# A change to a kernel

A Trainium2 kernel in raw Bass. Each change is traced through the code before it is run; then its result is given, and at the end why.

## The kernel

This version passes the check below. Parts that the changes do not touch are left out, as marked.

~~~python
from contextlib import ExitStack
import concourse.bass as bass
from concourse import mybir
F32 = mybir.dt.float32
BF16 = mybir.dt.bfloat16
ACT = mybir.ActivationFunctionType
ALU = mybir.AluOpType
AX = mybir.AxisListType
P = 128
NB = 8
L = 512
D = 128
NT = L // P
DI = 256
NH = DI // P
NS = 16
KC = 4
NE = 8
NODES = 6
HU = 8
GH = 4
COL = 32
RING = 4
EPS_LN = 1e-5
# ... lines 25 to 31 stand in the diff
WN = WA + 2 * P + 1
def need(e, sem, value):
    if isinstance(value, int) and value <= 0:
        return
    e.wait_ge(sem, value)
def build(nc, a):
    f = lambda name, shape: nc.dram_tensor(name, shape, F32).ap()
    w_d = f("w_d", (NODES, P, WN))
    dB_d = f("dB_d", (NB, NS, 2, L))
    hs_d = f("hs_d", (NB, NS, L))
    x2T_d, x2_d, x3_d = f("x2T_d", (NB, P, L)), f("x2_d", (NB, P, NT * D)), f("x3_d", (NB, P, NT * D))
    nodes_d = f("nodes_d", ((NODES + 1) * NB, P, L))
    with ExitStack() as ctx:
        def sb(name, shape, dt=F32):
            return ctx.enter_context(nc.sbuf_tensor(name, shape, dt))
        def sem(name):
            return ctx.enter_context(nc.semaphore(name))
        bank_x = ctx.enter_context(nc.psum_tensor("bank_x", [P, 2, 1024], F32))
        bank_s = ctx.enter_context(nc.psum_tensor("bank_s", [P, 2, 512], F32))
        bank_o = ctx.enter_context(nc.psum_tensor("bank_o", [P, 512], F32))
        bank_m = ctx.enter_context(nc.psum_tensor("bank_m", [P, 512], F32))
        ident = sb("ident", [P, P])
        identb = sb("identb", [P, P], BF16)
        half = sb("half", [P, NT])
        eps_ln, eps_node = sb("eps_ln", [P, NT]), sb("eps_node", [P, NT])
# ... lines 57 to 64 left out
        woh = sb("woh", [P, NH, D])
        bmt = sb("bmt", [P, NH, NS])
        cmt = sb("cmt", [NS, DI])
        mean_w = sb("mean_w", [P, NS])
        rw = sb("rw", [P, NE])
        rb = sb("rb", [P, NE])
        rank = sb("rank", [P, NE])
        xw = sb("xw", [P, NE * D])
        xb = sb("xb", [NE, D])
        wc = sb("wc", [P, 3, P])
        lngb = sb("lngb", [P, 2, D])
        big = sb("big", [P, 30 * 1024])
        xs_all = big[:, 0:8192]
# ... lines 78 to 83 stand in the diff
        o = [0]
        def cut(n):
            o[0] += n
            return at[:, o[0] - n:o[0]]
        st_qk = [cut(WA + 2 * L) for _ in range(2)]
        st_v = [cut(P + L) for _ in range(2)]
        st_o = [cut(P + 2)[:, 0:P + 1] for _ in range(2)]
        q_sb = [cut(L) for _ in range(RING)]
        qf, kf = cut(L), cut(L)
        qp = cut(3 * L // 2).bitcast(BF16).rearrange("p (t n) -> p t n", t=3)
        kp_ = cut(3 * L // 2).bitcast(BF16).rearrange("p (t n) -> p t n", t=3)
        ot_sb = cut(L)
        assert o[0] <= 15 * 1024, o
        atb = big[:, 24576:30720]
        o2 = [0]
# ... lines 99 to 105 stand in the diff
        x2s = cut2(L)
        x3s = cut2(L)
        nm = cut2(32).rearrange("p (g n) -> p g n", g=2)
        mr = cut2(16)
        mp = cut2(24).bitcast(BF16)
        mT = cut2(64).bitcast(BF16)
# ... lines 112 to 125 left out
        xt = cutw(L).rearrange("p (t d) -> p t d", t=NT)
        hn = cutw(L)
        hT = cutw(L)
        cbuf = cutw(NH * (L + KC)).rearrange("p (h n) -> p h n", h=NH)
        tg = cutw(NH * L).rearrange("p (h n) -> p h n", h=NH)
        yh = cutw(NH * L).rearrange("p (h n) -> p h n", h=NH)
# ... lines 132 to 136 left out
        hsb = cutw(L)[0:NS, :]
        x2w, x2Tw, esum = cutw(L), cutw(L), cutw(L)
        lg = cutw(NT * NE).rearrange("p (t e) -> p t e", t=NT)
        lge = cutw(NT * NE).rearrange("p (t e) -> p t e", t=NT)
        lgm = cutw(NT * NE).rearrange("p (t e) -> p t e", t=NT)
# ... lines 142 to 145 left out
        mgT = cutw(L)[0:NE, :]
        sta = cutw(NT * 6).rearrange("p (t s) -> p t s", t=NT)
        mva = cutw(NT * 2).rearrange("p (t s) -> p t s", t=NT)
        mvb = cutw(NT * 2).rearrange("p (t s) -> p t s", t=NT)
        rsa, rsa0, rsb, rsb0 = cutw(NT), cutw(NT), cutw(NT), cutw(NT)
        scaled = [x.rearrange("p h n -> p (h n)").rearrange("p (e d) -> p e d", e=NE) for x in (ab, rl)]
        pk_sb = at[:, 0:NODES * PKC].rearrange("p (c n) -> p c n", c=NODES)
        po_sb = at[:, NODES * PKC:NODES * (PKC + WN)].rearrange("p (c n) -> p c n", c=NODES)
# ... lines 154 to 157 left out
        sec = lambda t, h: t[:, h * 512:(h + 1) * 512]
        s_w = sem("weights_in")
        s_id = sem("identity_ready")
        s_c = sem("constants_ready")
# ... lines 162 to 164 left out
        S = {}
        credit = []
        def now(e, name, b, n=1, k=None):
            e.wait_ge(S[name], n * b + (n if k is None else k) + 1)
        def before(e, name, b, n=1):
            e.wait_ge(S[name], n * b + 1)
# ... lines 171 to 192 left out
        kc, kn = Kind(), Kind()
        kc.node, kc.hd, kc.terms, kc.loads_qk, kc.loads_v = False, 8, TERMS_8, 1, 1
        kn.node, kn.hd, kn.terms, kn.loads_qk, kn.loads_v = True, 16, TERMS_16, 3, 2
# ... lines 196 to 200 left out
        def at_(c, q, r):
            x = Kind()
            x.q, x.r = q + r // RING, r % RING
            x.u = RING * x.q + x.r
            if isinstance(q, int):
                if not 0 <= x.u < U:
                    return None
                c = kc if x.u < UC else kn
            x.c, x.un = c, x.u - UC
            x.b = 2 * x.q + x.r // 2
            x.half = x.r % 2
            x.turn = x.q - QC * c.node
            return x
        def only(x, node):
            return x if x is not None and x.c.node == node else None
# ... lines 216 to 245 left out
        def staged(e, body, depth):
            for b in range(depth - 1):
                body(b)
            with e.Fori(depth - 1, NB) as it:
                body(it)
            for b in range(NB, NB + depth - 1):
                body(b)
        def batch(b):
            return not isinstance(b, int) or 0 <= b < NB
        @block.sync
        def _(sp):
# ... lines 257 to 264 left out
            def row(t, i):
                return t[bass.ds(i, 1)].rearrange("o p n -> (o p) n")
            def when(*waits):
                for x, v in waits:
                    need(sp, x, v)
                    if not isinstance(v, int):
                        sp.sem_inc(passed, 1)
            def tokens(t, i):
                return t[bass.ds(i, 1)].rearrange("o (t p) d -> p (o t) d", p=P)
            def body(b):
                if batch(b):
                    when((S["a_hn"], b + 1))
                    sp.dma_start(xt, tokens(a["x"], b)).then_inc(S["a_x"], 16)
                if isinstance(b, int) and b == 0:
                    weights(first_weights, s_w)
                if isinstance(b, int) and b == 1:
                    weights(other_weights, s_w2)
                    sp.dma_start(pk_sb, a["pk"].rearrange("c p n -> p c n")).then_inc(S["p_in"], 16)
                b = b - 3
                if batch(b):
                    when((S["a_mb_ev"], b + 2))
                    for t, first in ((0, COL), (1, 0)):
                        sp.dma_start(dB_d[bass.ds(b, 1)][:, :, t, :].rearrange("o n l -> (o n) l"),
                                     dbx[first:first + NS, :]).then_inc(S["a_dB_out"], 16)
            staged(sp, body, 4)
            sp.wait_ge(S["a_dB_out"], 32 * NB + 1)
            sp.dma_start(db, dB_d.rearrange("b n t l -> (b n) t l")).then_inc(S["r_in"], 16)
# ... lines 292 to 316 stand in the diff
                t, done = st_qk[x.half], S[f"c_qk{x.half}"]
                when((S["c_kh_ps"], x.u - 1), *[(S["c_qh_ps"], x.un - 1)] * x.c.node)
                if x.c.node:
                    when((S["c_store"], 16 * (x.un + 1)))
                    sp.dma_start(t[:, 0:WA], row(w_d, x.un // NB)[:, 0:WA]).then_inc(done, 16)
                    sp.dma_start(t[:, WA:WA + L], row(nodes_d, x.un)).then_inc(done, 16)
                    sp.dma_start(t[:, WA + L:WA + 2 * L], row(nodes_d, (x.un // 40) * NB + x.un % NB)).then_inc(done, 16)
                else:
                    sp.dma_start(t[:, WA:WA + L], row(x2T_d, x.u // 2)).then_inc(done, 16)
            def load_v(x):
                if x is None:
                    return
                t, done = st_v[x.half], S[f"c_v{x.half}"]
                when((S["c_v_ev"], x.u - 1))
                if x.c.node:
                    when((S["c_store"], 16 * (x.un + 1)))
                    sp.dma_start(t[:, 0:P], row(w_d, x.un // NB)[:, WA:WA + P]).then_inc(done, 16)
                    sp.dma_start(t[:, P:P + L], row(nodes_d, ((x.un // NB + 1) // 2) * NB + x.un % NB)).then_inc(done, 16)
                else:
                    sp.dma_start(t[:, P:P + L], row(x2T_d, x.u // 2)).then_inc(done, 16)
            def load_o(x):
# ... lines 338 to 341 left out
                sp.dma_start(st_o[x.half], row(w_d, x.un // NB)[:, WA + P:WN]).then_inc(S[f"c_o{x.half}"], 16)
            def stack(x):
                if x is None:
                    return
                n = x.c.np_
                done = S[f"c_stk{x.r}"]
                k_parts, q_parts = (kp_, qp) if x.c.node else (kp_[0:n], kp_[n:2 * n])
                when((S["c_ex"], 16 * (x.u - RING + 1)), (S["c_sp"], 2 * x.u + 1))
                for i, (_, part) in enumerate(x.c.terms):
                    sp.dma_start(kst[i * x.c.hd:(i + 1) * x.c.hd, x.r, :, :], k_parts[0:n, part, :]).then_inc(done, 16)
                when((S["c_sp"], 2 * x.u + 2))
                for i, (part, _) in enumerate(x.c.terms):
                    sp.dma_start(qst[i * x.c.hd:(i + 1) * x.c.hd, x.r, :, :], q_parts[0:n, part, :]).then_inc(done, 16)
            def store(x):
# ... lines 356 to 359 left out
                sp.dma_start(row(nodes_d, x.un + NB), no_sb).then_inc(S["c_store"], 16)
            def store_x3(x):
# ... lines 362 to 365 left out
                sp.dma_start(row(nodes_d, x.b), no_sb).then_inc(S["c_store"], 16)
                sp.dma_start(row(x3_d, x.b), x3s).then_inc(S["c_x3out"], 16)
            def load_x2(x):
                x = only(x, False)
                if x is None or not x.half:
# ... lines 371 to 380 stand in the diff
            load_qk(at_(kc, 0, 3))
            stack(at_(kc, 0, 2))
            def body(c, q, r):
                load_qk(at_(c, q, r + 4))
                load_v(at_(c, q, r + 2))
                load_x2(at_(c, q, r))
                store(at_(c, q, r - 1))
                load_o(at_(c, q, r + 1))
                stack(at_(c, q, r + 3))
                store_x3(at_(c, q, r - 1))
            units(sp, body)
            store(at_(kn, QU - 1, RING - 1))
            sp.wait_ge(S["c_store"], 16 * (NB + NODES * NB))
            sp.wait_ge(S["c_x3out"], 16 * NB)
            def body(b):
                if batch(b):
                    when((S["f_tT_ps"], b + 1))
                    sp.dma_start(no_sb, row(nodes_d, b + NODES * NB)).then_inc(S["f_n_in"], 16)
                b = b - 1
                if batch(b):
                    when((S["f_z"], b + 1))
                    sp.dma_start(x2s, row(x3_d, b)).then_inc(S["f_x3_in"], 16)
                b = b - 1
                if batch(b):
                    when((S["f_y"], b + 2))
                    sp.dma_start(tokens(a["out"], b), x3s.rearrange("p (t d) -> p t d", t=NT)).then_inc(S["f_out"], 16)
            staged(sp, body, 3)
            sp.wait_ge(S["f_out"], 16 * NB + 1)
        @block.gpsimd
        def _(pool):
            for x in credit:
                pool.sem_inc(x, 1)
            pool.memset(ident[:, :], 0.0).then_inc(s_id, 1)
            pool.memset(identb[:, :], 0.0).then_inc(s_id, 1)
            pool.memset(half[:, :], -0.5).then_inc(s_c, 1)
            pool.memset(eps_ln[:, :], EPS_LN).then_inc(s_c, 1)
            pool.memset(eps_node[:, :], EPS_NODE).then_inc(s_c, 1)
            pool.memset(mean_w[:, :], 1.0 / DI).then_inc(s_c, 1)
# ... lines 419 to 429 stand in the diff
                pool.wait_ge(*link)
# ... lines 431 to 451 stand in the diff
                pool.tensor_tensor(src, src, dst[:, 0, :], ALU.subtract).then_inc(S["c_pool"], 1)
                need(pool, S["c_pool"], base + 2)
                pool.sem_inc(passed, 1)
                pool.tensor_copy(dst[:, 1, :], src).then_inc(S["c_pool"], 1)
                need(pool, S["c_pool"], base + 3)
                pool.tensor_tensor(dst[:, 2, :], src, dst[:, 1, :], ALU.subtract).then_inc(done, n)
            def split(x):
                if x is None:
                    return
                base = 3 * UC + 6 * x.un if x.c.node else 3 * x.u
                before_ = at_(x.c, x.q, x.r - 1)
                if before_ is not None:
                    need(pool, S[f"c_stk{before_.r}"], stacked(before_))
                need(pool, S["c_kf_ev"], x.u + 1)
                pool.sem_inc(passed, 1)
                in_parts(kf, kp_, base, S["c_sp"], 1 if x.c.node else 2)
                if x.c.node:
                    need(pool, S["c_qf_ev"], x.un + 1)
                    pool.sem_inc(passed, 1)
                    in_parts(qf, qp, base + 3, S["c_sp"], 1)
            def residual_rstd(x):
                x = only(x, False)
# ... lines 474 to 480 stand in the diff
                residual_rstd(at_(c, q, r - 1))
                split(at_(c, q, r + 3))
            units(pool, body)
            def body(b):
                if batch(b - 1):
                    rstd(mv2, rs20, rs2, eps_ln[:, :], (S["f_mv2"], b + 1), (S["f_rs2_link"], b + 1), S["f_rs2"])
                if batch(b):
                    rstd(mv, rs0, rs, eps_node[:, :], (S["f_mv"], b + 2), (S["f_rs_link"], b + 2), S["f_rs"])
            staged(pool, body, 2)
# ... lines 490 to 495 stand in the diff
            def body(b):
                b0, b1, b2 = b, b - 1, b - 2
                if batch(b2):
                    now(act, "a_z_ev", b2, NH)
# ... lines 500 to 502 left out
                    act.activation(ab, ab, ACT.Exp, scale=-1.0).then_inc(S["a_ab"], 1)
                    now(act, "a_ab", b2, 2)
                    act.activation(ab, ab, ACT.Ln, bias=1.0).then_inc(S["a_ln"], 1)
                if batch(b0):
                    now(act, "a_hT_ps", b0)
                    before(act, "a_win_ps", b0)
                    act.activation(hT, bank_m[:, :], ACT.Identity, bias=gb[:, 1:2], scale=gb[:, 0:1]).then_inc(S["a_hT_ev"], 1)
                if batch(b1):
                    now(act, "a_yh", b1)
                    now(act, "a_g_ev", b1)
                    act.activation(tg, yh, ACT.Tanh).then_inc(S["a_th"], 1)
                if batch(b0):
                    now(act, "a_win_ps", b0)
                    before(act, "a_yh", b0)
                    act.activation(cbuf[:, :, KC:KC + L], bx0.rearrange("p (h n) -> p h n", h=NH), ACT.Copy).then_inc(S["a_xs_ev"], 1)
                    before(act, "a_xs", b0)
                    act.activation(tg, bx1.rearrange("p (h n) -> p h n", h=NH), ACT.Tanh, scale=0.5).then_inc(S["a_tg"], 1)
                if batch(b2):
                    now(act, "a_mb_ps", b2)
                    before(act, "a_dB_out", b2, 32)
                    act.activation(dbx[0:NS, :], bank_o[0:NS, :], ACT.Copy)
                    act.activation(dbx[COL:COL + NS, :], bank_o[COL:COL + NS, :], ACT.Copy).then_inc(S["a_mb_ev"], 1)
            staged(act, body, 3)
# ... lines 526 to 531 stand in the diff
                for e_ in range(NE):
                    i = act.activation(scaled[t % 2][:, e_, :], bank_x[:, t % 2, e_ * D:(e_ + 1) * D], ACT.Identity, scale=lgm[:, t, e_:e_ + 1])
                i.then_inc(S["b_sc"], 1)
            def body(b):
                b1, b2 = b - 1, b - 2
                if batch(b1):
                    now(act, "b_xT_ps", b1)
                    before(act, "b_e_ps", b1, NT)
                    act.activation(hT, bank_m[:, :], ACT.Copy).then_inc(S["b_xT_ev"], 1)
# ... lines 541 to 549 left out
                    act.activation(mgT, bank_m[0:NE, :], ACT.Copy).then_inc(S["b_mgT_ev"], 1)
                    for t in range(1, NT):
                        scale(b1, t)
                if batch(b2):
# ... lines 554 to 630 stand in the diff
            ev_kh(at_(kc, 0, 2))
            def body(c, q, r):
                x, last, ahead = at_(c, q, r), at_(c, q, r - 1), at_(c, q, r + 3)
                for k in range(2):
# ... lines 635 to 658 left out
            with act.Fori(0, NB) as b:
                now(act, "f_tT_ps", b)
                before(act, "f_nm", b)
                act.activation(ctxT, bank_m[:, :], ACT.Copy).then_inc(S["f_tT_ev"], 1)
        @block.tensor
        def _(pe):
# ... lines 665 to 667 left out
            def body(b):
                b0, b1, b2 = b, b - 1, b - 2
# ... lines 670 to 699 left out
            pe.wait_ge(S["a_g_ev"], NB + 1)
            pe.wait_ge(S["a_z_ev"], NH * NB + 1)
            for c in range(NODES):
# ... lines 703 to 705 left out
                mm = pe.matmul(bank_s[:, 0, NODES + c:NODES + c + 1], wv(c, "Wv"), vec(c, 2), start=True, stop=True)
            mm.then_inc(S["p_mm"], 1)
            pe.wait_ge(S["p_ev"], 1)
            pe.wait_ge(S["a_mb_ev"], NB + 1)
# ... lines 710 to 772 stand in the diff
                    need(pe, *reader[0])
                reader[0] = (sem_, value)
            def proj_q(x):
                x = only(x, True)
# ... lines 777 to 781 left out
                pe.matmul(bank_m[:, :], t[:, 0:P], t[:, WA:WA + L], start=True, stop=True).then_inc(S["c_qT_ps"], 1)
            def proj_kh(x):
                if x is None:
                    return
                t = st_qk[x.half]
                need(pe, S[f"c_qk{x.half}"], loaded(x, kn.loads_qk))
                misc(S["c_kf_ev"], x.u + 1)
                w, src = (t[:, 2 * P:3 * P], t[:, WA + L:WA + 2 * L]) if x.c.node else (wc[:, x.half, :], t[:, WA:WA + L])
                pe.matmul(bank_m[:, :], w, src, start=True, stop=True).then_inc(S["c_kh_ps"], 1)
            def proj_qh(x):
# ... lines 792 to 796 left out
                pe.matmul(bank_m[:, :], st_qk[x.half][:, P:2 * P], q_sb[x.r], start=True, stop=True).then_inc(S["c_qh_ps"], 1)
            def value(x):
# ... lines 799 to 806 left out
                mm.then_inc(S["c_v_ps"], 1)
# ... lines 808 to 817 left out
            def maxima(x, k):
                if x is None:
                    return
                G = 2 * x.u + k
                need(pe, S["c_nm_ok"], G + 1)
                misc(S["c_mT_ev"], G + 1)
                pe.matmul(bank_m[0:48, 0:P], mp[:, 0:48], identb[:, :], start=True, stop=True).then_inc(S["c_mT_ps"], 1)
            def scoresT(x, k, i):
                G = 2 * x.u + k
                kp, h = i // GH, GH * k + i % GH
# ... lines 828 to 834 left out
                mm.then_inc(S["c_st_ps"], 1)
            def output(x, k, kp, step, steps):
                if x is None or not 0 <= step < steps:
                    return
                G = 2 * x.u + k
# ... lines 840 to 849 left out
                if step == steps - 1:
                    mm.then_inc(S["c_pv_ps"], 1)
            def turn(x, k):
                if x is None:
                    return
                G = 2 * x.u + k
# ... lines 856 to 859 left out
                mm.then_inc(S["c_ot_ps"], 1)
            def turn_ctx(x):
# ... lines 862 to 868 left out
                mm.then_inc(S["c_cT_ps"], 1)
            def out_proj(x):
# ... lines 871 to 876 left out
                pe.matmul(bank_m[:, :], st_o[x.half][:, 0:P], ctxT, start=True, stop=True).then_inc(S["c_wo_ps"], 1)
            def turn_x3(x):
                x = only(x, False)
                if x is None or not x.half:
                    return
                need(pe, S["c_x3"], x.b + 1)
                misc(S["c_x3T_ev"], x.b + 1)
# ... lines 884 to 892 stand in the diff
                scores(at_(kc, 0, 0), 0, n)
            maxima(at_(kc, 0, 0), 0)
            for n in range(12):
                scores(at_(kc, 0, 0), 1, n)
# ... lines 897 to 942 left out
            with pe.Fori(0, NB) as b:
                now(pe, "f_n_in", b, 16)
                before(pe, "f_tT_ev", b)
                for t in range(NT):
                    mm = pe.transpose(bank_m[:, t * P:(t + 1) * P], no_sb[:, t * P:(t + 1) * P], ident[:, :])
                mm.then_inc(S["f_tT_ps"], 1)
# ... lines 949 to 955 stand in the diff
                for t in range(NT):
                    dve.bn_stats(st_[:, t, :], src[:, t * D:(t + 1) * D]).then_inc(link, 1)
                need(dve, link, base + NT)
# ... lines 959 to 975 left out
                    return self.per * self.b + 1 + self.n
                def wait(self, back=0):
                    dve.wait_ge(self.sem, self.base() - back)
# ... lines 979 to 985 stand in the diff
                    now(dve, "a_x", b0, 16)
                    before(dve, "a_hn", b0)
                    stats(xtf, sta, mva, S["a_link"], NT * b0 + 1, S["a_mv"])
# ... lines 989 to 1002 left out
                if batch(b1):
                    now(dve, "a_th", b1)
                    now(dve, "a_yh", b1)
                    dve.scalar_tensor_tensor(halves(xs_all, b1), flat(tg), 1.0, flat(yh), ALU.add, ALU.mult).then_inc(S["a_xs"], 1)
# ... lines 1007 to 1009 left out
                if batch(b1):
                    now(dve, "a_z_ps", b1)
                    before(dve, "a_mb_ps", b1)
                    for h in range(NH):
                        dve.tensor_scalar(rl[:, h, :], bank_s[:, h, :], cv[:, h, KC + 2:KC + 3], None, ALU.add).then_inc(S["a_z_ev"], 1)
# ... lines 1015 to 1030 left out
            dve.tensor_tensor(hT, db[:, 1, :], db[:, 0, :], ALU.mult).then_inc(S["r_bx"], 1)
            dve.wait_ge(S["r_dA"], 1)
            dve.wait_ge(S["r_bx"], 1)
            dve.tensor_tensor_scan(hs, hn, hT, 0.0, ALU.mult, ALU.add).then_inc(S["r_hs"], 1)
# ... lines 1035 to 1046 left out
            i.then_inc(S["p_ev"], 1)
            dve.wait_ge(S["p_mm"], 2)
            dve.tensor_copy(po_sb[:, :, WN - 1], bank_o[:, 0:NODES]).then_inc(S["p_ev"], 1)
            def body(b):
                b0, b1, b2 = b, b - 1, b - 2
# ... lines 1052 to 1073 left out
                    dve.tensor_tensor(flat(yh), flat(yh), halves(sg_all, b0), ALU.mult).then_inc(S["b_y"], 1)
# ... lines 1075 to 1082 left out
                    dve.tensor_tensor(lgm, lgm, mx.unsqueeze(2).broadcast_to([P, NT, NE]), ALU.mult).then_inc(S["b_mg"], 1)
# ... lines 1084 to 1088 left out
                if batch(b0):
# ... lines 1090 to 1094 left out
                    stats(tg[:, 0, :], sta, mva, A.sem, A.base(), S["b_mv"])
                if batch(b1):
# ... lines 1097 to 1100 left out
                    dve.tensor_tensor(tg[:, 1, :], bank_s[:, 0, :], hn, ALU.add).then_inc(S["b_acc"], 1)
# ... lines 1102 to 1106 left out
                if batch(b1):
# ... lines 1108 to 1113 left out
                    stats(tg[:, 1, :], sta, mvb, B.sem, B.base(), S["b_mv2"])
# ... lines 1115 to 1118 left out
            def reduce(x, k, n):
# ... lines 1120 to 1122 left out
                dve.tensor_reduce(nm[:, k, n:n + 1], bank_s[:, n % 2, :], AX.X, ALU.max, negate=True).then_inc(S["c_red"], 1)
            def parts(x, k, step):
                if x is None:
                    return
                G = 2 * x.u + k
# ... lines 1128 to 1140 left out
            def divide(x, k, step):
                if x is None:
                    return
                G = 2 * x.u + k
                w = GH * x.c.hd
                if step == 0:
                    need(dve, S["c_ot_ps"], G + 1)
                    dve.reciprocal(rec, o4[:, :, :, x.c.hd]).then_inc(S["c_sum"], 1)
# ... lines 1149 to 1154 left out
                dve.tensor_tensor(dst.rearrange("p t (h m) -> p t h m", h=GH), o4[:, :, :, 0:x.c.hd],
                                  rec.unsqueeze(3).broadcast_to([P, NT, GH, x.c.hd]), ALU.mult).then_inc(S["c_ot_ev"], 1)
            def node_out(x):
# ... lines 1158 to 1162 left out
                dve.scalar_tensor_tensor(no_sb, bank_m[:, :], st_o[x.half][:, P:P + 1], q_sb[x.r], ALU.add, ALU.add).then_inc(S["c_wo_ev"], 1)
            def residual(x, step):
# ... lines 1165 to 1172 left out
                    need(dve, S["c_xlink"], (NT + 1) * x.b + 1)
                    stats(ctx_sb, stt, mv, S["c_xlink"], (NT + 1) * x.b + 1, S["c_mv"])
                if step == 2:
                    need(dve, S["c_rs"], x.b + 1)
# ... lines 1177 to 1183 stand in the diff
                parts(at_(kc, 0, 0), 0, step)
            for n in range(12):
                reduce(at_(kc, 0, 0), 1, n)
            def body(c, q, r):
                x, last = at_(c, q, r), at_(c, q, r - 1)
                for k in range(2):
                    for i in range(8):
                        for j, group in enumerate(led(c, q, r, k, i)):
                            if i == paced(x, 4, 6):
                                divide(*((last, 1) if k == 0 else (x, 0)), j)
                            reduce(*group)
                            if i in (2, 3):
                                parts(*led_group(c, q, r, k), 2 * (i - 2) + j)
                        if (k, i) == (0, paced(x, 5, 7)):
                            residual(last, 0)
                        if (k, i) == (1, 0):
                            residual(last, 1)
                            node_out(last)
                        if (k, i) == (1, 3):
                            residual(last, 2)
# ... lines 1204 to 1210 left out
            def body(b):
                b0, b1, b2 = b, b - 1, b - 2
# ... lines 1213 to 1275 left out
~~~

## The check

Each version is built for the chip and then run in the instruction-level simulator with its race detector on. The run must end, and the outputs must be finite and agree with the reference within bounds. A version can fail by a data race, a semaphore race, a deadlock, NaN or inf, wrong values, a read of memory that it has not written, or a refusal by the build. The simulator fills memory that was never written with NaN and refuses most reads of bytes that still belong to an earlier tile.

## Change 1, to the kernel above

~~~diff
--- before.py
+++ after.py
@@ -25,7 +25,7 @@
 EPS_NODE = 1e-6
 TERMS_16 = [(0, 0), (0, 1), (0, 2), (1, 0), (1, 1), (2, 0)]
 TERMS_8 = [(a, b) for a in range(3) for b in range(3)]
-ROWS_TOP = 128
+TWO_ONES = 1.00193786621093750
 PK = ["WeQ", "WqP", "WeKT", "WkP", "WeVT", "Wv", "Wo"]
 PKC = len(PK) * P + 3 + 4
 WA = 3 * P + 2
@@ -78,6 +78,7 @@
         sg_all = big[:, 8192:16384]
         qst = big[:, 0:8192].bitcast(BF16).rearrange("p (u h n) -> p u h n", u=RING, h=HU)
         kst = big[:, 8192:16384].bitcast(BF16).rearrange("p (u h n) -> p u h n", u=RING, h=HU)
+        kst_f = big[:, 8192:16384].rearrange("p (u n) -> p u n", u=RING)
         PT = big[:, 16384:24576].rearrange("p (k h c n) -> p k h c n", k=2, h=GH, c=2)
         wk = big[:, 16384:30720]
         at = sb("at", [P, 15 * 1024])
@@ -99,7 +100,8 @@
         def cut2(n):
             o2[0] += n
             return atb[:, o2[0] - n:o2[0]]
-        vaug = [cut2(NT * HU * COL).rearrange("p (c h m) -> p c h m", c=NT, h=HU) for _ in range(2)]
+        vaug = [at[:, o_ * 1024:(o_ + 1) * 1024].rearrange("p (c h m) -> p c h m", c=NT, h=HU) for o_ in (10, 11)]
+        assert NT * HU * COL == 1024 and max(o[0], NODES * (PKC + WN + 1)) <= 10 * 1024
         ctx_sb = cut2(L)
         ctxT = cut2(L)
         no_sb = cut2(L)
@@ -292,25 +294,6 @@
             sp.wait_ge(S["r_hs"], 1)
             sp.dma_start(hs_d.rearrange("b n l -> (b n) l"), hs).then_inc(S["r_out"], 16)
             sp.wait_ge(S["r_out"], 16)
-            def body(b):
-                if batch(b):
-                    when((S["b_mv"], b + 1), (S["b_c_ps"], 2 * b + 1))
-                    sp.dma_start(xt, tokens(a["x"], b)).then_inc(S["b_x"], 16)
-                    sp.dma_start(hsb, row(hs_d, b)).then_inc(S["b_hs"], 16)
-                if isinstance(b, int) and b == 0:
-                    sp.wait_ge(S["p_ev"], 2)
-                    sp.dma_start(w_d.rearrange("c p n -> p c n"), po_sb).then_inc(S["p_out"], 16)
-                b = b - 2
-                if batch(b):
-                    when((S["b_x2"], b + 2))
-                    sp.dma_start(row(x2_d, b), x2w).then_inc(S["b_out"], 16)
-                    when((S["b_x2T_ev"], b + 2))
-                    sp.dma_start(row(x2T_d, b), x2Tw).then_inc(S["b_outT"], 16)
-            staged(sp, body, 3)
-            sp.wait_ge(S["b_out"], 16 * NB + 1)
-            sp.wait_ge(S["b_outT"], 16 * NB + 1)
-            sp.wait_ge(S["p_out"], 16)
-            sp.wait_ge(S["c_ones"], 3)
             def load_qk(x):
                 if x is None:
                     return
@@ -371,10 +354,32 @@
                     return
                 when((S["c_x3"], x.b))
                 sp.dma_start(x2s, row(x2_d, x.b)).then_inc(S["c_x2in"], 16)
-            load_qk(at_(kc, 0, 0))
-            load_qk(at_(kc, 0, 1))
-            load_v(at_(kc, 0, 0))
-            stack(at_(kc, 0, 0))
+            def body(b):
+                if batch(b):
+                    when((S["b_mv"], b + 1), (S["b_c_ps"], 2 * b + 1))
+                    sp.dma_start(xt, tokens(a["x"], b)).then_inc(S["b_x"], 16)
+                    sp.dma_start(hsb, row(hs_d, b)).then_inc(S["b_hs"], 16)
+                if isinstance(b, int) and b == 0:
+                    sp.wait_ge(S["p_ev"], 2)
+                    sp.dma_start(w_d.rearrange("c p n -> p c n"), po_sb).then_inc(S["p_out"], 16)
+                if isinstance(b, int) and b == NB:
+                    sp.wait_ge(S["b_outT"], 16 * (NB - 2) + 1)
+                    sp.wait_ge(S["p_out"], 16)
+                    load_qk(at_(kc, 0, 0))
+                    load_qk(at_(kc, 0, 1))
+                    load_v(at_(kc, 0, 0))
+                if isinstance(b, int) and b == NB + 1:
+                    sp.wait_ge(S["c_ones"], RING)
+                    stack(at_(kc, 0, 0))
+                b = b - 2
+                if batch(b):
+                    when((S["b_x2"], b + 2))
+                    sp.dma_start(row(x2_d, b), x2w).then_inc(S["b_out"], 16)
+                    when((S["b_x2T_ev"], b + 2))
+                    sp.dma_start(row(x2T_d, b), x2Tw).then_inc(S["b_outT"], 16)
+            staged(sp, body, 3)
+            sp.wait_ge(S["b_out"], 16 * NB + 1)
+            sp.wait_ge(S["b_outT"], 16 * NB + 1)
             load_v(at_(kc, 0, 1))
             load_qk(at_(kc, 0, 2))
             stack(at_(kc, 0, 1))
@@ -419,11 +424,13 @@
             pool.memset(cbuf[:, :, 0:KC], 0.0).then_inc(s_c, 1)
             for e_ in range(NE):
                 pool.memset(rank[:, e_:e_ + 1], float(NE - e_)).then_inc(s_c, 1)
+            for j in range(2):
+                pool.memset(vaug[j], 1.0).then_inc(s_c, 1)
             pool.wait_ge(s_id, 2)
             for m in (ident, identb):
                 pool.affine_select(out=m[:, :], in_=m[:, :], compare_op=ALU.not_equal, fill=1.0, base=0,
                                    pattern=[[-1, P]], channel_multiplier=1).then_inc(s_id, 1)
-            pool.wait_ge(s_c, 5 + NE)
+            pool.wait_ge(s_c, 7 + NE)
             def rstd(mv_, t0, t1, eps, ready, link, done):
                 pool.wait_ge(*ready)
                 pool.tensor_tensor(t0, mv_[:, :, 1], eps, ALU.add).then_inc(link[0], 1)
@@ -431,21 +438,6 @@
                 pool.tensor_tensor(t1, t0, half[:, :], ALU.pow).then_inc(done, 1)
             with pool.Fori(0, NB) as b:
                 rstd(mva, rsa0, rsa, eps_ln[:, :], (S["a_mv"], b + 2), (S["a_rs_link"], b + 2), S["a_rs"])
-            def body(b):
-                if batch(b):
-                    rstd(mva, rsa0, rsa, eps_ln[:, :], (S["b_mv"], b + 2), (S["b_rs_link"], b + 2), S["b_rs"])
-                b = b - 1
-                if batch(b):
-                    rstd(mvb, rsb0, rsb, eps_ln[:, :], (S["b_mv2"], b + 2), (S["b_rs2_link"], b + 2), S["b_rs2"])
-            staged(pool, body, 2)
-            pool.wait_ge(S["b_x2T_ev"], NB + 1)
-            pool.wait_ge(S["b_out"], 16 * NB + 1)
-            pool.wait_ge(S["b_outT"], 16 * NB + 1)
-            pool.memset(kst[64:P, :, :, :], 1.0).then_inc(S["c_ones"], 1)
-            for j in range(2):
-                pool.wait_ge(S["c_ones"], j + 1)
-                pool.memset(vaug[j], 1.0).then_inc(S["c_ones"], 1)
-            pool.wait_ge(S["c_ones"], 3)
             def in_parts(src, dst, base, done, n):
                 pool.tensor_copy(dst[:, 0, :], src).then_inc(S["c_pool"], 1)
                 need(pool, S["c_pool"], base + 1)
@@ -474,7 +466,20 @@
                 if x is None or not x.half:
                     return
                 rstd(mv, rs0, rs, eps_ln[:, :], (S["c_mv"], x.b + 1), (S["c_plink"], x.b + 1), S["c_rs"])
-            split(at_(kc, 0, 0))
+            def body(b):
+                if batch(b):
+                    rstd(mva, rsa0, rsa, eps_ln[:, :], (S["b_mv"], b + 2), (S["b_rs_link"], b + 2), S["b_rs"])
+                if isinstance(b, int) and b == NB:
+                    pool.wait_ge(S["b_y"], NB + 1)
+                    pool.wait_ge(S["b_rs2"], NB)
+                    for r in range(RING):
+                        pool.memset(kst_f[64:P, r, :], TWO_ONES).then_inc(S["c_ones"], 1)
+                        pool.wait_ge(S["c_ones"], r + 1)
+                    split(at_(kc, 0, 0))
+                b = b - 1
+                if batch(b):
+                    rstd(mvb, rsb0, rsb, eps_ln[:, :], (S["b_mv2"], b + 2), (S["b_rs2_link"], b + 2), S["b_rs2"])
+            staged(pool, body, 2)
             split(at_(kc, 0, 1))
             split(at_(kc, 0, 2))
             def body(c, q, r):
@@ -490,6 +495,7 @@
         @block.scalar
         def _(act):
             act.wait_ge(s_w, 16 * N_W)
+            act.wait_ge(s_c, 7 + NE)
             act.activation(aneg[:, 0:1], alog[:, :], ACT.Exp).then_inc(S["r_A"], 1)
             act.wait_ge(S["r_A"], 1)
             act.activation(aneg[:, 1:2], aneg[:, 0:1], ACT.Copy, scale=-1.0).then_inc(S["r_A"], 1)
@@ -526,6 +532,75 @@
             act.wait_ge(S["r_in"], 16)
             act.wait_ge(S["r_A"], 2)
             act.activation(hn, db[:, 0, :], ACT.Exp, scale=aneg[:, 1:2]).then_inc(S["r_dA"], 1)
+            def ev_qT(x):
+                x = only(x, True)
+                if x is None:
+                    return
+                need(act, S["c_qT_ps"], x.un + 1)
+                need(act, S["c_wo_ev"], x.un - RING + 1)
+                act.activation(q_sb[x.r], bank_m[:, :], ACT.Identity, bias=st_qk[x.half][:, 3 * P:3 * P + 1]).then_inc(S["c_q_ev"], 1)
+            def ev_kh(x):
+                if x is None:
+                    return
+                need(act, S["c_kh_ps"], x.u + 1)
+                if x.c.node:
+                    need(act, S["c_sp"], 2 * x.u - 1)
+                    act.activation(kf, bank_m[:, :], ACT.Identity, bias=st_qk[x.half][:, 3 * P + 1:WA]).then_inc(S["c_kf_ev"], 1)
+                else:
+                    need(act, S["c_sp"], 2 * x.u)
+                    act.activation(kf, bank_m[:, :], ACT.Copy).then_inc(S["c_kf_ev"], 1)
+            def ev_qh(x):
+                x = only(x, True)
+                if x is None:
+                    return
+                need(act, S["c_qh_ps"], x.un + 1)
+                need(act, S["c_sp"], 2 * x.u)
+                act.activation(qf, bank_m[:, :], ACT.Copy).then_inc(S["c_qf_ev"], 1)
+            def ev_v(x):
+                if x is None:
+                    return
+                need(act, S["c_v_ps"], x.u + 1)
+                need(act, S["c_pv_ps"], 4 * (x.u - 2) + 4)
+                act.activation(vaug[x.half][:, :, :, 0:x.c.hd],
+                               bank_m[:, 0:NT * x.c.np_].rearrange("p (k h m) -> p k h m", k=NT, h=HU), ACT.Copy).then_inc(S["c_v_ev"], 1)
+            def ev_m(x, k):
+                if x is None:
+                    return
+                G = 2 * x.u + k
+                need(act, S["c_mT_ps"], G + 1)
+                need(act, S["c_m_dma"], 16 * G)
+                act.activation(mT[0:48, :], bank_m[0:48, 0:P], ACT.Copy).then_inc(S["c_mT_ev"], 1)
+                need(act, S["c_mT_ev"], G + 1)
+                act.dma_start(qst[x.c.R:x.c.R3, x.r, GH * k:GH * k + GH, :], mT[0:48, :]).then_inc(S["c_m_dma"], 16)
+            def ev_pv(x, k):
+                if x is None:
+                    return
+                G = 2 * x.u + k
+                need(act, S["c_pv_ps"], 2 * G + 2)
+                need(act, S["c_ot_ps"], G)
+                act.activation(ot_sb, bank_o[:, :], ACT.Copy).then_inc(S["c_pv_ev"], 1)
+            def ev_cT(x):
+                x = only(x, True)
+                if x is None:
+                    return
+                need(act, S["c_cT_ps"], x.un + 1)
+                need(act, S["c_wo_ps"], x.un)
+                act.activation(ctxT, bank_m[:, :], ACT.Copy).then_inc(S["c_cT_ev"], 1)
+            def ev_x3T(x):
+                x = only(x, False)
+                if x is None or not x.half:
+                    return
+                need(act, S["c_x3T_ps"], x.b + 1)
+                need(act, S["c_store"], 16 * x.b)
+                act.activation(no_sb, bank_m[:, :], ACT.Copy).then_inc(S["c_x3T_ev"], 1)
+            def exp(x, k, i):
+                G = 2 * x.u + k
+                kp, h = i // GH, i % GH
+                need(act, S["c_st_ps"], 8 * G + i + 1)
+                if h == 0:
+                    need(act, S["c_pv_ps"], 2 * (G - 1) + kp + 1)
+                act.activation(PT[:, kp, h, :, :], bank_x[:, i % 2, :].rearrange("p (c n) -> p c n", c=2),
+                               ACT.Exp, scale=x.c.scale).then_inc(S["c_ex"], 1)
             def scale(b, t):
                 now(act, "b_e_ps", b, NT, t + 1)
                 need(act, S["b_red"], NT * b + t)
@@ -554,77 +629,9 @@
                     now(act, "b_x2T_ps", b2)
                     before(act, "b_outT", b2, 16)
                     act.activation(x2Tw, bank_m[:, :], ACT.Copy).then_inc(S["b_x2T_ev"], 1)
+                if isinstance(b, int) and b == NB:
+                    ev_kh(at_(kc, 0, 0))
             staged(act, body, 3)
-            def ev_qT(x):
-                x = only(x, True)
-                if x is None:
-                    return
-                need(act, S["c_qT_ps"], x.un + 1)
-                need(act, S["c_wo_ev"], x.un - RING + 1)
-                act.activation(q_sb[x.r], bank_m[:, :], ACT.Identity, bias=st_qk[x.half][:, 3 * P:3 * P + 1]).then_inc(S["c_q_ev"], 1)
-            def ev_kh(x):
-                if x is None:
-                    return
-                need(act, S["c_kh_ps"], x.u + 1)
-                if x.c.node:
-                    need(act, S["c_sp"], 2 * x.u - 1)
-                    act.activation(kf, bank_m[:, :], ACT.Identity, bias=st_qk[x.half][:, 3 * P + 1:WA]).then_inc(S["c_kf_ev"], 1)
-                else:
-                    need(act, S["c_sp"], 2 * x.u)
-                    act.activation(kf, bank_m[:, :], ACT.Copy).then_inc(S["c_kf_ev"], 1)
-            def ev_qh(x):
-                x = only(x, True)
-                if x is None:
-                    return
-                need(act, S["c_qh_ps"], x.un + 1)
-                need(act, S["c_sp"], 2 * x.u)
-                act.activation(qf, bank_m[:, :], ACT.Copy).then_inc(S["c_qf_ev"], 1)
-            def ev_v(x):
-                if x is None:
-                    return
-                need(act, S["c_v_ps"], x.u + 1)
-                need(act, S["c_pv_ps"], 4 * (x.u - 2) + 4)
-                act.activation(vaug[x.half][:, :, :, 0:x.c.hd],
-                               bank_m[:, 0:NT * x.c.np_].rearrange("p (k h m) -> p k h m", k=NT, h=HU), ACT.Copy).then_inc(S["c_v_ev"], 1)
-            def ev_m(x, k):
-                if x is None:
-                    return
-                G = 2 * x.u + k
-                need(act, S["c_mT_ps"], G + 1)
-                need(act, S["c_m_dma"], 16 * G)
-                act.activation(mT[0:48, :], bank_m[0:48, 0:P], ACT.Copy).then_inc(S["c_mT_ev"], 1)
-                need(act, S["c_mT_ev"], G + 1)
-                act.dma_start(qst[x.c.R:x.c.R3, x.r, GH * k:GH * k + GH, :], mT[0:48, :]).then_inc(S["c_m_dma"], 16)
-            def ev_pv(x, k):
-                if x is None:
-                    return
-                G = 2 * x.u + k
-                need(act, S["c_pv_ps"], 2 * G + 2)
-                need(act, S["c_ot_ps"], G)
-                act.activation(ot_sb, bank_o[:, :], ACT.Copy).then_inc(S["c_pv_ev"], 1)
-            def ev_cT(x):
-                x = only(x, True)
-                if x is None:
-                    return
-                need(act, S["c_cT_ps"], x.un + 1)
-                need(act, S["c_wo_ps"], x.un)
-                act.activation(ctxT, bank_m[:, :], ACT.Copy).then_inc(S["c_cT_ev"], 1)
-            def ev_x3T(x):
-                x = only(x, False)
-                if x is None or not x.half:
-                    return
-                need(act, S["c_x3T_ps"], x.b + 1)
-                need(act, S["c_store"], 16 * x.b)
-                act.activation(no_sb, bank_m[:, :], ACT.Copy).then_inc(S["c_x3T_ev"], 1)
-            def exp(x, k, i):
-                G = 2 * x.u + k
-                kp, h = i // GH, i % GH
-                need(act, S["c_st_ps"], 8 * G + i + 1)
-                if h == 0:
-                    need(act, S["c_pv_ps"], 2 * (G - 1) + kp + 1)
-                act.activation(PT[:, kp, h, :, :], bank_x[:, i % 2, :].rearrange("p (c n) -> p c n", c=2),
-                               ACT.Exp, scale=x.c.scale).then_inc(S["c_ex"], 1)
-            ev_kh(at_(kc, 0, 0))
             ev_v(at_(kc, 0, 0))
             ev_kh(at_(kc, 0, 1))
             ev_m(at_(kc, 0, 0), 0)
@@ -710,63 +717,6 @@
             for c in range(NODES):
                 mm = pe.matmul(bank_o[:, c:c + 1], po_sb[:, c, WA + P:WA + 2 * P], bv_sb[:, c:c + 1], start=True, stop=True)
             mm.then_inc(S["p_mm"], 1)
-            def experts(b, t):
-                need(pe, S["b_sc"], NT * b + t)
-                for j in range(2):
-                    mm = pe.matmul(sec(bank_x[:, t % 2, :], j), hT[:, t * P:(t + 1) * P], xw[:, j * 512:(j + 1) * 512],
-                                   start=True, stop=True)
-                mm.then_inc(S["b_e_ps"], 1)
-            def states(b, h):
-                pe.matmul(bank_s[:, h, :], cmt[:, h * P:(h + 1) * P], hsb, start=True, stop=True).then_inc(S["b_c_ps"], 1)
-            def body(b):
-                b0, b1, b2 = b, b - 1, b - 2
-                if batch(b1):
-                    now(pe, "b_x1", b1)
-                    need(pe, S["b_x2T_ev"], b1)
-                    for t in range(NT):
-                        mm = pe.transpose(bank_m[:, t * P:(t + 1) * P], hn[:, t * P:(t + 1) * P], ident[:, :])
-                    mm.then_inc(S["b_xT_ps"], 1)
-                if batch(b0):
-                    now(pe, "b_hs", b0, 16)
-                    before(pe, "b_y", b0)
-                    need(pe, S["b_acc"], b0)
-                    states(b0, 0)
-                if batch(b1):
-                    now(pe, "b_xT_ev", b1)
-                    for t in range(NT):
-                        mm = pe.matmul(bank_m[:, t * NE:(t + 1) * NE], hT[:, t * P:(t + 1) * P], rw[:, :], start=True, stop=True)
-                    mm.then_inc(S["b_lg_ps"], 1)
-                if batch(b0):
-                    states(b0, 1)
-                if batch(b1):
-                    experts(b1, 0)
-                    experts(b1, 1)
-                if batch(b0):
-                    now(pe, "b_y", b0)
-                    before(pe, "b_mv", b0)
-                    for t in range(NT):
-                        for k in range(NH):
-                            mm = pe.matmul(bank_o[:, t * P:(t + 1) * P], yh[:, k, t * P:(t + 1) * P], woh[:, k, :],
-                                           start=(k == 0), stop=(k == NH - 1))
-                    mm.then_inc(S["b_yo_ps"], 1)
-                if batch(b1):
-                    now(pe, "b_mg", b1)
-                    for t in range(NT):
-                        mm = pe.transpose(bank_m[0:NE, t * P:(t + 1) * P], lgm[:, t, :], ident[:, :])
-                    mm.then_inc(S["b_mgT_ps"], 1)
-                    experts(b1, 2)
-                    now(pe, "b_mgT_ev", b1)
-                    for t in range(NT):
-                        mm = pe.matmul(bank_s[:, 0, t * P:(t + 1) * P], mgT[:, t * P:(t + 1) * P], xb[:, :], start=True, stop=True)
-                    mm.then_inc(S["b_yb_ps"], 1)
-                    experts(b1, 3)
-                if batch(b2):
-                    now(pe, "b_x2", b2)
-                    before(pe, "b_x2T_ev", b2)
-                    for t in range(NT):
-                        mm = pe.transpose(bank_m[:, t * P:(t + 1) * P], x2w[:, t * P:(t + 1) * P], ident[:, :])
-                    mm.then_inc(S["b_x2T_ps"], 1)
-            staged(pe, body, 3)
             reader = [None]
             def misc(sem_, value):
                 if reader[0] is not None:
@@ -884,9 +834,70 @@
                 for t in range(NT):
                     mm = pe.transpose(bank_m[:, t * P:(t + 1) * P], x3s[:, t * P:(t + 1) * P], ident[:, :])
                 mm.then_inc(S["c_x3T_ps"], 1)
-            pe.wait_ge(S["c_ones"], 3)
-            pe.wait_ge(S["b_x2T_ev"], NB + 1)
-            proj_kh(at_(kc, 0, 0))
+            def experts(b, t):
+                need(pe, S["b_sc"], NT * b + t)
+                for j in range(2):
+                    mm = pe.matmul(sec(bank_x[:, t % 2, :], j), hT[:, t * P:(t + 1) * P], xw[:, j * 512:(j + 1) * 512],
+                                   start=True, stop=True)
+                mm.then_inc(S["b_e_ps"], 1)
+            def states(b, h):
+                pe.matmul(bank_s[:, h, :], cmt[:, h * P:(h + 1) * P], hsb, start=True, stop=True).then_inc(S["b_c_ps"], 1)
+            def body(b):
+                b0, b1, b2 = b, b - 1, b - 2
+                if batch(b1):
+                    now(pe, "b_x1", b1)
+                    need(pe, S["b_x2T_ev"], b1)
+                    for t in range(NT):
+                        mm = pe.transpose(bank_m[:, t * P:(t + 1) * P], hn[:, t * P:(t + 1) * P], ident[:, :])
+                    mm.then_inc(S["b_xT_ps"], 1)
+                if batch(b0):
+                    now(pe, "b_hs", b0, 16)
+                    before(pe, "b_y", b0)
+                    need(pe, S["b_acc"], b0)
+                    states(b0, 0)
+                if batch(b1):
+                    now(pe, "b_xT_ev", b1)
+                    for t in range(NT):
+                        mm = pe.matmul(bank_m[:, t * NE:(t + 1) * NE], hT[:, t * P:(t + 1) * P], rw[:, :], start=True, stop=True)
+                    mm.then_inc(S["b_lg_ps"], 1)
+                if batch(b0):
+                    states(b0, 1)
+                if batch(b1):
+                    experts(b1, 0)
+                    experts(b1, 1)
+                if batch(b0):
+                    now(pe, "b_y", b0)
+                    before(pe, "b_mv", b0)
+                    for t in range(NT):
+                        for k in range(NH):
+                            mm = pe.matmul(bank_o[:, t * P:(t + 1) * P], yh[:, k, t * P:(t + 1) * P], woh[:, k, :],
+                                           start=(k == 0), stop=(k == NH - 1))
+                    mm.then_inc(S["b_yo_ps"], 1)
+                if batch(b1):
+                    now(pe, "b_mg", b1)
+                    for t in range(NT):
+                        mm = pe.transpose(bank_m[0:NE, t * P:(t + 1) * P], lgm[:, t, :], ident[:, :])
+                    mm.then_inc(S["b_mgT_ps"], 1)
+                    experts(b1, 2)
+                    now(pe, "b_mgT_ev", b1)
+                    for t in range(NT):
+                        mm = pe.matmul(bank_s[:, 0, t * P:(t + 1) * P], mgT[:, t * P:(t + 1) * P], xb[:, :], start=True, stop=True)
+                    mm.then_inc(S["b_yb_ps"], 1)
+                    experts(b1, 3)
+                if batch(b2):
+                    now(pe, "b_x2", b2)
+                    if isinstance(b, int) and b == NB + 1:
+                        misc(S["b_x2T_ev"], NB + 1)
+                    else:
+                        before(pe, "b_x2T_ev", b2)
+                    for t in range(NT):
+                        mm = pe.transpose(bank_m[:, t * P:(t + 1) * P], x2w[:, t * P:(t + 1) * P], ident[:, :])
+                    mm.then_inc(S["b_x2T_ps"], 1)
+                if isinstance(b, int) and b == NB:
+                    reader[0] = (S["b_x2T_ev"], NB)
+                    proj_kh(at_(kc, 0, 0))
+            staged(pe, body, 3)
+            pe.wait_ge(S["c_ones"], RING)
             value(at_(kc, 0, 0))
             proj_kh(at_(kc, 0, 1))
             for n in range(16):
@@ -949,7 +960,7 @@
         @block.vector
         def _(dve):
             dve.wait_ge(s_w, 16 * N_W)
-            dve.wait_ge(s_c, 5 + NE)
+            dve.wait_ge(s_c, 7 + NE)
             dve.tensor_scalar(cvh[:, :, :], cv[:, :, 0:KC + 1], 0.5, None, ALU.mult).then_inc(s_c, 1)
             dve.tensor_scalar(woh[:, :, :], w_out[:, :, :], 0.5, None, ALU.mult).then_inc(s_c, 1)
             def stats(src, st_, mv_, link, base, done):
@@ -979,7 +990,7 @@
             xtf = xt.rearrange("p t d -> p (t d)")
             halves = lambda t, b: t[:, bass.ds(b * NH * L, NH * L)]
             flat = lambda t: t.rearrange("p h n -> p (h n)")
-            dve.wait_ge(s_c, 5 + NE + 2)
+            dve.wait_ge(s_c, 7 + NE + 2)
             def body(b):
                 b0, b1, b2 = b, b - 1, b - 2
                 if batch(b0):
@@ -1177,7 +1188,6 @@
                     need(dve, S["c_x3T_ps"], x.b)
                     need(dve, S["c_x3out"], 16 * x.b)
                     normalise(x3s, ctx_sb, mv, rs, S["c_x3"])
-            dve.wait_ge(S["c_ones"], 3)
             for n in range(16):
                 reduce(at_(kc, 0, 0), 0, n)
             for step in range(4):
~~~

### Trace

**Step 1. Hunks in order.**
- `ROWS_TOP` goes and `TWO_ONES` comes in.
- `kst_f` is added, an fp32 view of `big[:, 8192:16384]`.
- `vaug` moves from `atb` to `at[10240:12288]`, so every later `cut2` buffer drops by 2048 words.
- Sync: the phase-b body moves below the helpers, with loads at `b == NB`, `stack` at `NB + 1`, new `b_outT`/`p_out` waits and `c_ones` to RING.
- Pool: `vaug` memsets go to the start and `s_c` counts 7 + NE. The body moves down and gains the `kst_f` memsets and `split(0,0)` at NB.
- Scalar: an `s_c` wait is added, the helpers move up, and `ev_kh` runs at NB.
- Tensor: the body moves down, `proj_kh` runs at NB, and `misc` serves the last x2T.
- Vector: new `s_c` values; the `c_ones` wait is dropped.

**Step 2. The constant.** bf16 1.0 is 0x3F80. Two of them give 0x3F803F80, whose fraction is 0x003F80 = 16256. 1 + 16256 / 2^23 = 1.0019378662109375, which is `TWO_ONES` exactly. `kst_f[64:P, r, :]` has 8192/4 = 2048 words = 4096 bf16 = HU·L. Four trips fill the old range. The operand is SBUF fp32 on Pool, which is legal.

**Step 3. Space in `at`.** WA = 386, WN = 643, PKC = 903. `pk_sb` and `po_sb` end at 6·1546 = 9276, and the assert covers 9282. The cuts are 2820 + 1280 + 260 + 2048 + 1024 + 1536 + 512 = 9480 words, at most 10240. `vaug` ends at 12288 of 15360. No printed buffer shares it. Lines 154 to 157 are left out.

**Step 4. `s_c`.** Pool increments for half, eps_ln, eps_node, mean_w and cbuf (5), NE ranks and two vaug: 7 + NE. The two Vector increments follow Vector's own wait for 7 + NE, so they cannot satisfy it early, and 7 + NE + 2 is the new total. Scalar waits for the memsets before its `ev_v` overwrites columns `0:hd`. PE reads `vaug` after `c_v_ev`, so the ones are ordered through Scalar. Whether a left-out Tensor line waits on `s_c` is not shown; `woh` is read after `b_y`, which Vector posts later than `woh`.

**Step 5. Sync at b = NB = 8.** Body 7 issued the x2T store of batch 5. The wait is 16·6 + 1 = 97, the credit plus all six stores issued so far, so no later store can fill it. `load_qk(0)`, `load_qk(1)` and `load_v(0)` read `x2T_d` row 0, landed. They write `st_qk` and `st_v` over old `pk_sb`. `p_out >= 16` means the `po_sb` read has finished, and the store waited for `p_ev` 2, after Vector's last write and `p_mm` 2. Both helpers' reuse waits are non-positive and skipped. This closes.

**Step 6. bank_m at b = NB.** PE transposes x2T of batch 6, then sets `reader[0] = (S["b_x2T_ev"], NB)`. With the credit, 8 means seven evacuations, batches 0 to 6. `proj_kh` waits for that through `misc`, and leaves `(c_kf_ev, 1)`. Scalar runs `ev_kh` after its batch-6 x2T evacuation, the same order. At NB + 1 = 9, `misc(S["b_x2T_ev"], NB + 1)` waits for `c_kf_ev >= 1` before batch 7's transposes; `value(0,0)` then waits for 9, all eight evacuations. No two engines meet in the bank.

**Step 7. Pool at b = NB.** Is `b_rs2 >= NB` reachable? Bodies 1 to 7 post batches 0 to 6, seven increments, and batch 7 is posted below the wait. Eight needs the credit. The credit list is left out, but `(S["b_rs2_link"], b + 2)`, `now` and `before` treat phase-b semaphores as credited, and `now` adds one. With it, 7 + 1 = 8 holds. `b_y >= 9` says all eight batches read `sg_all`, and presumably `xs_all`, in Vector's earlier lines (partly left out). The memsets thus follow the last `sg_all` read.

**Step 8. Could Pool's early `split` deadlock?** It blocks for `c_kf_ev >= 1` before `rstd(mvb)` of batch 7. That needs PE and Scalar at the ends of body 8. PE's body 8 needs `b_x1`(7), `b_mg`(7), `b_sc` and `b_x2`(6). The last needs `b_rs2`(6), posted in Pool body 7; `b_rs`(7) was posted there also. Nothing printed there asks for `b_rs2`(7), whose user is `b_x2`(7), awaited by PE only in body 9. Vector stats for batch 7 stand below the `b_mg` work. Sync performs its loads before waiting for `b_x2 >= 8`. No cycle appears.

**Step 9. Sync at b = 9.** `c_ones >= 4` and `c_sp` 1 and 2 come from Pool body 8, which needs no sync work beyond step 5. `stack(0,0)` writes `kst` rows 0 to 71 over the ones in 64 to 71, after the memsets, and `qst` over `xs_all`, after `b_y` through Pool. Batch 7's stores follow. Vector's x2(7) and Scalar's x2Tw(7) need stores of batch 6, issued in body 8. It proceeds.

**Step 10. The removed waits.** Formerly all attention work came behind `b_out` and `b_outT` reaching 129. Now batch 7's stores may still read `x2w` and `x2Tw` while unit 0 starts. Which early writes land in `wk`? `kf`, `kp_`, `qp`, `vaug` are in `at`. `PT` writes and `ctx_sb` come in the unit loop, after `ev_kh(0,2)` on Scalar; that needs `load_qk(0,2)`, issued after both full store waits. `x2s` likewise. `nm`, `mr`, `mp` and `mT` are written in the prologue, before that.

**Step 11. Does `nm` meet `x2Tw`?** `nm` starts at `wk` offset 8192 + 5·512 = 10752 and `mT` ends at 10888. The printed cuts through `yh` reach 4616. Lines 132 to 136 are left out; if they hold `ab`, `rl`, `dbx`, `db` and `hs` at 1024, 1024, 512, 1024, 512, then `hsb` ends at 9224 and `x2w`, `x2Tw` cover 9224 to 10248, clear by 504 words. `nm` then lies on `esum`'s end and `lg`, and the others on `lge`/`lgm`. Their readers finish before `b_x2`(7), which PE awaited before any score. The sizes are not printed, so this stays the weakest point.

**Step 12. Other banks.** `bank_s[:, 0]` was last read for `b_acc`(7), `bank_x` by the scales and `bank_o` for `b_x1`(7), all ahead of `b_x2`(7), awaited in PE body 9. Vector's removed `c_ones` wait is covered: `reduce` follows scores, which need the stack and PE's `c_ones >= RING`.

**Step 13. Weighing.** No fault is established. The riskiest new access is the prologue's `nm`/`mT` write beside the in-flight `x2Tw` store, kept apart only by addresses partly unprinted. The riskiest early bank access is `proj_kh` into `bank_m`, closed by `reader[0] = (S["b_x2T_ev"], NB)`. The forecast is a pass, with a data race as the main alternative.

Verdict before the run: it passes the check (chance of passing: 73 in 100).

### Result

The version passed the check.

## Why change 1 passed

A near version failed with a data race:

~~~text
RaceCondition: Serialization hazard (Pool instruction with Q7 core 4 writing SBUF partitions 64-79 then Pool instruction with Q7 core 0 writing SBUF partitions 64-79): the earlier instruction is Pool instruction #78 and engine Pool is only synchronized with Pool instructions through #77 when the current instruction issues; two Q7 cores both reading, or both writing, the same 16 SBUF partitions at the same time can corrupt data and hang the Pool engine (seen on trn2 hardware). Make the Pool engine wait for the earlier instruction's completion before it issues the current one.
Earlier instruction:
[cut]
~~~

From that version to this one:

~~~diff
--- before.py
+++ after.py
@@ -472,4 +472,5 @@
                 if isinstance(b, int) and b == NB:
                     pool.wait_ge(S["b_y"], NB + 1)
+                    pool.wait_ge(S["b_rs2"], NB)
                     for r in range(RING):
                         pool.memset(kst_f[64:P, r, :], TWO_ONES).then_inc(S["c_ones"], 1)
~~~

The fragile place is Pool's first `pool.memset(kst_f[64:P, r, :], TWO_ONES)`. The preceding Pool compute instruction is the power in `rstd(mvb, ...)` for batch 6, issued at the end of body 7; body 8 runs no `mva` work. That power writes `rsb` from partition 0, so core 4 writes partitions 64 to 79. The memset starts at partition 64, where core 0 writes those same partitions. The buffers differ, yet both instructions write one 16-partition group.

`pool.wait_ge(S["b_rs2"], NB)` keeps it right: one credit plus seven increments for batches 0 to 6 make 8, so that power is complete. Without the line, the near version was stopped: core 4 then core 0 writing 64-79, Pool synchronized only through #77. Instruction #78 is likely that power, since `rstd` waits on its link before it. `b_y` comes from Vector and was not enough to cover it.

The Trainium skill's GPSIMD page says consecutive Pool instructions are no barrier between cores. The write-write rule and the count of cores from the operand's start come from the message. Afterwards `pool.wait_ge(S["c_ones"], r + 1)` completes each memset before `split`'s full-height copy. On the PSUM side, `reader[0] = (S["b_x2T_ev"], NB)` guards `bank_m`.

On a chip. No chip run of this version is shown, and a pass in the simulator leaves that open.

The trace in hindsight. The forecast was right. Step 6 closed the early `bank_m` use, and steps 7 and 8 showed the waits can be met. But step 7 took the `b_rs2` wait only as a reachability question: no step asked which Q7 cores write partitions 64 to 79 around the new memsets, so the decisive hazard went unexamined.

Step 11 is false in "the others on `lge`/`lgm`": by its own offsets `mr` is 10784 to 10800 and `lg` ends at 10792, while `mT` ends at 10888, 32 words past `lgm` at 10856. Its buffer sizes were a guess. Steps 6 (`value`), 7 (the credit) and 12 rested on left-out lines. The pass settles, in the simulator, the credit count and the doubt over `x2Tw`.

To carry over. When a Pool instruction on operands starting at a partition other than 0 is placed next to one starting at 0, check for a completion wait between them wherever different Q7 cores serve the same 16 partitions, even if the buffers differ.
